# A change to a kernel

A Trainium2 kernel in raw Bass. Each change is traced through the code before it is run; then its result is given, and at the end why.

## The inputs

From the reference program:

~~~python
kernel_name = 'mk_conv_attn_hybrid_d4_conv_nchw128_r4_69c72a'
~~~

The reference program's inputs, by name, type and shape:

~~~text
x: float32 [4, 32, 16, 16]
L0_conv_wq: float32 [4, 32]
L0_conv_bq: float32 [4]
L0_conv_wk: float32 [4, 32]
L0_conv_bk: float32 [4]
L0_conv_wv: float32 [32, 32]
L0_conv_bv: float32 [32]
L0_conv_gamma: float32 [1]
L1_conv_gn_weight: float32 [32]
L1_conv_gn_bias: float32 [32]
L1_conv_w1: float32 [64, 32]
L1_conv_b1: float32 [64]
L1_conv_w2: float32 [32, 64]
L1_conv_b2: float32 [32]
L2_attn_Wq: float32 [32, 32]
L2_attn_Wk: float32 [32, 32]
L2_attn_Wv: float32 [32, 32]
L2_ffn_sigma: float32 [16]
L2_ffn_phi: float32 [1024, 16]
L2_ffn_M_u: float32 [4, 3, 32, 32]
L2_ffn_M_phi_plus: float32 [4, 16, 32, 32]
L2_ffn_M_phi_minus: float32 [4, 16, 32, 32]
L2_ffn_log_weights: float32 [4]
L2_ffn_gumbel: float32 [4]
L3_attn_mask: bool [4, 1024]
L3_attn_wq_w: float32 [512, 32]
L3_attn_wq_b: float32 [512]
L3_attn_wk_w: float32 [512, 32]
L3_attn_wk_b: float32 [512]
L3_attn_wv_w: float32 [512, 32]
L3_attn_wv_b: float32 [512]
L3_attn_dense_w: float32 [32, 512]
L3_attn_dense_b: float32 [32]
L3_ffn_router_w: float32 [32, 8]
L3_ffn_router_b: float32 [8]
L3_ffn_expert_w: float32 [8, 32, 32]
L3_ffn_expert_b: float32 [8, 32]
~~~

## The kernel

This version passes the check below. Parts that the changes do not touch are left out, as marked.

~~~python
from contextlib import ExitStack
import numpy as np
import concourse.bass as bass
from concourse import mybir
B, C, HW = 4, 32, 16
N = HW * HW
P = 128
NH = N // P
PAD = HW + 2
KN = 9
HEADS = 16
HG = HEADS // 4
KF = 16
NRES = 4
# ... lines 15 to 17 left out
TAPS = 3
PH = 4
NA = N // PH
# ... lines 21 to 31 left out
(COL_BQ, COL_BK, COL_GAMMA, COL_BV, COL_GNW, COL_GNB, COL_B1, COL_B2, COL_SIGMA,
# ... lines 33 to 35 left out
TROWS = C // PH
TBLK = TROWS * N
LAGS = NA // 8
C1 = dict(ident=128, center=128, mean=128)
# ... lines 40 to 48 left out
    return out, at
P1, W1 = places(C1)
P2, W2 = places(C2)
# ... lines 52 to 58 stand in the diff
            return ctx.enter_context(nc.sbuf_tensor(name, shape, dt))
        sems = {}
        def s(name):
            if name not in sems:
                sems[name] = ctx.enter_context(nc.semaphore(name))
            return sems[name]
        x_cl = sb("x_cl", [P, N])
        w0_sb = sb("w0_sb", [P, 3, P])
        col = sb("col", [P, NCOL])
        c1_sb = sb("c1_sb", [P, W1])
        c2_sb = sb("c2_sb", [P, W2])
        c3_sb = sb("c3_sb", [P, W3])
        c4_sb = sb("c4_sb", [P, W4])
# ... lines 72 to 77 stand in the diff
        wva_sb = sb("wva_sb", [P, HG, P + 1])
        dwbd_sb = sb("dwbd_sb", [P, HG, P])
        kone_sb = sb("kone_sb", [P, 2])
# ... lines 81 to 84 left out
        center = part(c1_sb, P1, "center")
        meanw = part(c1_sb, P1, "mean")
# ... lines 87 to 113 left out
        rgt = sb("rgt", [P, N])
        pr = sb("pr", [P, B, NH * N])
        pT = sb("pT", [P, B, NH, N])
        x0 = sb("x0", [P, N])
# ... lines 118 to 128 left out
        gy = sb("gy", [P, N])
# ... lines 130 to 136 left out
        sim = sb("sim", [P, NH, KN * B])
        ge = sb("ge", [P, KN - 1, NH, (KN - 1) * B], BF16)
        wts = sb("wts", [P, NH, KN * B])
        wsum = sb("wsum", [P, NH, B])
        wprod = sb("wprod", [P, KN, NH, P])
        enh = sb("enh", [P, N])
        hid = sb("hid", [P, 2, N])
        xe = sb("xe", [P, N])
        x1 = sb("x1", [P, N])
        sq = sb("sq", [P, N])
        rstd = sb("rstd", [P, N])
        xln = sb("xln", [P, N])
        w2_sb = sb("w2_sb", [P, P])
        g2 = sb("g2", [P, N])
        t2 = sb("t2", [P, N])
# ... lines 152 to 165 left out
        ych = sb("ych", [P, N])
        t3 = sb("t3", [P, N])
# ... lines 168 to 193 left out
        ps = ctx.enter_context(nc.psum_tensor("ps", [P, 8, 512], F32))
        def bank(i, lo=0, hi=512):
            return ps[:, i, lo:hi]
# ... lines 197 to 209 left out
        def tap_bank(n):
            return bank(tap_banks[n]).rearrange("p (a q x) -> p a q x", a=LAGS, q=PH)
        def tap_column(g):
            return tap_bank(g // 2)[:, :, :, LAGS * (g % 2):LAGS * (g % 2) + LAGS]
        def new_taps(k, n):
            return gtap[:, k, :, PH:2 * PH, 2 * n:2 * n + 2, :].rearrange("p a q g b -> p a q (g b)")
# ... lines 216 to 225 left out
        def flat(tile):
            return tile[:, :, :].rearrange("p h n -> p (h n)")
        loads = [
            ("in_x", [(x_cl, x)]),
            ("in_b", [(c1_sb, c1)]),
            ("in_phi", [(phi_sb, phi)]),
# ... lines 232 to 238 stand in the diff
        first_loads = [
            ("in_cols", [(col, cols)]),
            ("in_w0", [(w0_sb, w0)]),
        ]
        landed = {name: 16 * len(group) for name, group in loads + first_loads}
# ... lines 244 to 250 left out
        def _(sp):
            for name, group in loads:
                for dst, src in group:
                    sp.dma_start(full(dst), src).then_inc(s(name), 16)
            sp.wait_ge(s("taps_low"), 4)
            for part_rows, parts in ((range(1), (0, 1)), (range(1, PH), (0,)), (range(1, PH), (1,))):
                if part_rows[0]:
                    sp.wait_ge(s("filled"), filled["gtap"])
                    sp.wait_ge(s("taps_late"), parts[0] + 1)
                for r in part_rows:
                    for c in range(PH):
                        src = gtap[32 * c:32 * c + 32, :, :, PH - r:2 * PH - r, :, :].rearrange("p k a q g b -> p k a (q g b)")
                        for k in parts:
                            sp.dma_start(ftap[32 * r:32 * r + 32, k, :, c, :], src[:, k, :, :]).then_inc(s("ftap"), 16)
# ... lines 265 to 268 left out
        def _(pool):
# ... lines 270 to 276 left out
            pool.wait_ge(s("in_cols"), landed["in_cols"])
            pool.wait_ge(s("in_phi"), landed["in_phi"])
            phases = phi_sb[:, :].rearrange("p (q s j) -> p q s j", q=2, s=2)
            step(g.tensor_tensor(phases, phases, col[:, None, COL_SGN:COL_SGN + 2, None].broadcast_to([P, 2, 2, NA]), ALU.mult))
# ... lines 281 to 283 left out
            g.memset(gtap[:, :, 0, 0:PH, :, 0], 0.0).then_inc(s("filled"), 1)
            pool.wait_ge(s("in_b"), landed["in_b"])
            g.tensor_scalar(ident_neg[:, :], ident, -1.0, None, ALU.mult).then_inc(s("filled"), 1)
            pool.wait_ge(s("in_mstu"), landed["in_mstu"])
# ... lines 288 to 290 left out
            step(g.tensor_tensor(muw[:, 0:2, :], muw[:, 0:2, :], muw[:, 2:4, :], ALU.add))
            g.tensor_tensor(mumix[:, :], muw[:, 0, :], muw[:, 1, :], ALU.add).then_inc(s("mumix"), 1)
# ... lines 293 to 298 left out
            for h in range(NH):
                g.tensor_copy(xa[:, h, :, C - 1], col[:, COL_COS + h:COL_COS + h + 1].broadcast_to([P, B]))
                g.tensor_copy(xa[:, h, :, XA - 1], col[:, COL_SIN + h:COL_SIN + h + 1].broadcast_to([P, B])
                              ).then_inc(s("filled"), 1)
            g.tensor_scalar(ident_bn[:, :], ident, -1.0, None, ALU.mult).then_inc(s("filled"), 1)
            pool.wait_ge(s("in_c"), landed["in_c"])
# ... lines 305 to 312 left out
            step(g.tensor_tensor(segw[:, 0:2, :], segw[:, 0:2, :], segw[:, 2:4, :], ALU.add))
            g.tensor_tensor(segm[:, :], segw[:, 0, :], segw[:, 1, :], ALU.add).then_inc(s("segm"), 1)
            pool.wait_ge(s("in_g"), landed["in_g"])
            pool.wait_ge(s("enh"), 1)
            g.tensor_scalar(w3_sb[:, WQ:WE], w3_sb[:, WQ:WE], col[:, COL_ONE:COL_ONE + 1], None, ALU.add
                            ).then_inc(s("w3"), 1)
            for h in range(NH):
                pool.wait_ge(s("xlt"), h + 1)
                src = xlt[:, B * h:B * h + B, 0:C - 1]
                g.tensor_scalar(xa[:, h, :, 0:C - 1], src, col[:, COL_COS + h:COL_COS + h + 1], None, ALU.mult)
                g.tensor_scalar(xa[:, h, :, C:XA - 1], src, col[:, COL_SIN + h:COL_SIN + h + 1], None, ALU.mult
                                ).then_inc(s("xa"), 1)
        @block.scalar
        def _(act):
            a = nc.scalar
            step_count = [0]
            def step(ins):
                step_count[0] += 1
# ... lines 331 to 337 stand in the diff
                step(a.activation(rstd[:, :], var_ps, ACT.Ln, bias=wl[:, 31:32]))
                a.activation(rstd[:, :], rstd[:, :], ACT.Exp, scale=-0.5).then_inc(s("ln_rstd"), 1)
            def token_rstd(nth, centred):
                a.activation(sq4[:, :, :], centred, ACT.Square).then_inc(s("sq4"), 1)
                act.wait_ge(s("var4"), nth)
                step(a.activation(rs4[:, :], rs4[:, :], ACT.Ln, scale=1.0 / C, bias=wl[:, 31:32]))
                a.activation(rs4[:, :], rs4[:, :], ACT.Exp, scale=-0.5).then_inc(s("rs4"), 1)
            def stack_high(nth):
                for h in range(NH):
                    act.wait_ge(s("xlt"), 2 * nth - 1 + h)
                    a.activation(xst[:, B * h:B * h + B, 0:3:2, :],
                                 xlt[:, B * h:B * h + B, None, :].broadcast_to([P, B, 2, C]), ACT.Copy
                                 ).then_inc(s("x_high"), 1)
                act.wait_ge(s("xs_ps"), 2 * nth - 1)
                a.activation(xs[:, 0, :, :].rearrange("p b n -> p (b n)"), bank(7).bitcast(F16)[:, 0:512], ACT.Copy
                             ).then_inc(s("xs_a"), 1)
            def taps_high(n):
                act.wait_ge(s("tap_ps"), n + 1)
                a.activation(new_taps(0, n), tap_bank(n), ACT.Copy
                             ).then_inc(s("taps_high"), 1)
            def taps_low(n):
                act.wait_ge(s("tap_rest"), n + 1)
                a.activation(new_taps(1, n), tap_bank(n), ACT.Copy
                             ).then_inc(s("taps_low"), 1)
            def taps_late(k):
                early, now = gtap[:, k, :, 0:PH, :, :], gtap[:, k, :, PH:2 * PH, :, :]
                act.wait_ge(s("taps_high" if k == 0 else "taps_low"), 4)
                a.activation(early[:, :, :, :, 1:LAGS], now[:, :, :, :, 0:LAGS - 1], ACT.Copy)
                a.activation(early[:, 1:LAGS, :, :, 0], now[:, 0:LAGS - 1, :, :, LAGS - 1], ACT.Copy).then_inc(s("taps_late"), 1)
            for name, group in first_loads:
                for dst, src in group:
                    act.dma_start(full(dst), src).then_inc(s(name), 16)
            a.preload_act_table_set("natural_log_exp_and_others")
            act.wait_ge(s("in_cols"), landed["in_cols"])
            a.activation(wl[:, 16:17], col[:, COL_SIGMA:COL_SIGMA + 1], ACT.Ln).then_inc(s("sig"), 1)
            act.wait_ge(s("sig"), 1)
            a.activation(wl[:, 17:18], wl[:, 16:17], ACT.Exp, scale=0.25).then_inc(s("sig"), 1)
            act.wait_ge(s("lmax"), 1)
            a.activation(wl[:, 4:8], wl[:, 0:4], ACT.Exp, bias=wl[:, 8:9]).then_inc(s("lexp"), 1)
            act.wait_ge(s("qk0"), 2)
            a.activation(k0[:, :], bank(7, 0, N), ACT.Identity, bias=col[:, COL_BK:COL_BK + 1]).then_inc(s("k0"), 1)
            act.wait_ge(s("v0_ps"), 1)
            a.activation(vtok[:, :, :, :].rearrange("p h b c -> p (h b c)"), bank(5, 0, N), ACT.Copy).then_inc(s("v0"), 1)
            act.wait_ge(s("gbv"), 1)
            a.activation(xg[:, :], x_cl[:, :], ACT.Identity, bias=wl[:, 30:31]).then_inc(s("xg"), 1)
            for b in range(B):
                act.wait_ge(s("nmax0"), b + 1)
                for h in range(NH):
                    ins = a.activation(pr[:, b, N * h:N * h + N], sc_bank[:, b, h, :], ACT.Exp,
# ... lines 387 to 389 left out
            a.activation(pT[:, 3, 1, :], bank(3, 0, N), ACT.Copy).then_inc(s("pT0_b"), 1)
            act.wait_ge(s("rex_ps"), 1)
            a.activation(rgt[:, :], bank(4, 0, N), ACT.Copy, scale=col[:, COL_GAMMA:COL_GAMMA + 1]).then_inc(s("rgt"), 1)
# ... lines 393 to 397 left out
            a.activation(rs[:, 1:2], rs[:, 0:1], ACT.Exp, scale=-0.5).then_inc(s("gn_rstd"), 1)
# ... lines 399 to 402 left out
            for dx in range(3):
                a.activation(y3[:, dx, :, :], yp[:, :, dx:dx + HW], ACT.Copy).then_inc(s("y3"), 1)
# ... lines 405 to 408 left out
            a.activation(sums[:, :], bank(4, 0, N), ACT.Copy).then_inc(s("sums"), 1)
# ... lines 410 to 412 left out
            step(a.activation(flat(nt), flat(n2), ACT.Ln, scale=float(2 ** 40)))
            a.activation(flat(rn), flat(nt), ACT.Exp, scale=-0.5, bias=wl[:, 29:30]).then_inc(s("rn0"), 1)
            act.wait_ge(s("cnt"), 2)
            a.activation(cnt_bf[:, :], cnt[:, :], ACT.Identity, bias=wl[0:B, 32:33]).then_inc(s("cnt_bf"), 1)
# ... lines 417 to 422 stand in the diff
            step(a.activation(gmu[:, 4:5], gmu[:, 3:4], ACT.Exp, scale=-0.5))
            step(a.activation(gmu[:, 5:6], gmu[:, 4:5], ACT.Copy, scale=col[:, COL_GNW:COL_GNW + 1]))
            a.activation(gy[:, :].rearrange("p (r c) -> p r c", c=HW), shifted(yp, 0, 0), ACT.Identity,
                         scale=gmu[:, 5:6], bias=col[:, COL_GNB:COL_GNB + 1]).then_inc(s("gy"), 1)
            taps_late(1)
# ... lines 428 to 435 stand in the diff
            for b in range(B):
                act.wait_ge(s("nmax2"), b + 1)
                for h in range(NH):
                    ins = a.activation(pr[:, b, 128 * h:128 + 256 * h], bank(b, 128 * h, 128 + 256 * h), ACT.Exp,
                                       bias=nmax[:, h, b:b + 1], accum_out=psum[:, h, b:b + 1])
                ins.then_inc(s("p2"), 1)
            act.wait_ge(s("pT2_ps"), 4)
# ... lines 443 to 455 stand in the diff
                act.wait_ge(s("qk3_ps"), t + 1)
                if t >= 4:
                    act.wait_ge(s("qk3"), t - 3)
                a.activation(ee[:, t % 4, :], bank(t % 4), ACT.Exp, bias=wl[:, 28:29]).then_inc(s("qk3_exp"), 1)
                if t in (7, 11):
                    p = (t - 7) // 4
                    act.wait_ge(s("kxt_ps"), p + 1)
                    a.activation(kxt[:, p, :], bank(4 + p), ACT.Copy).then_inc(s("kxt"), 1)
                if t in (13, 15):
                    p = (t - 13) // 2
                    act.wait_ge(s("kvd_ps"), p + 1)
                    for b in (2 * p, 2 * p + 1):
                        a.activation(kvd[:, b, :, :], bank(6 + b % 2, 0, HG * KV).rearrange("p (g n) -> p g n", g=HG), ACT.Copy
                                     ).then_inc(s("kvd"), 1)
            for bp in range(2):
                act.wait_ge(s("rT_ps"), 2 * bp + 2)
                a.activation(rT[:, bp, :], bank(4 + bp, 0, 128).bitcast(BF16), ACT.Copy).then_inc(s("rT"), 1)
# ... lines 473 to 476 left out
            a.activation(lx[:, :, :], lx[:, :, :], ACT.Exp).then_inc(s("lexp4"), 1)
            for h in range(NH):
                act.wait_ge(s("fin_ps"), h + 1)
                a.activation(x_out[:, 128 * h:128 * h + 128].rearrange("p (r n) -> p r n", r=2),
                             ps[:, 4 + 2 * h:6 + 2 * h, 0:64], ACT.Identity,
                             bias=col[:, COL_DB:COL_DB + 1]).then_inc(s("x_out"), 1)
        @block.vector
        def _(dve):
            v = nc.vector
            chain_count = [0]
            def small(ins):
# ... lines 488 to 497 stand in the diff
                dve.wait_ge(s("rs4"), nth)
                for h in range(NH):
                    gs = slice(B * h, B * h + B)
                    v.tensor_tensor(xlt[:, gs, :], centred[:, gs, :], rs4[:, gs, None].broadcast_to([P, B, C]), ALU.mult
                                    ).then_inc(s("xlt"), 1)
                for h in range(NH):
                    gs = slice(B * h, B * h + B)
                    dve.wait_ge(s("x_high"), 2 * nth - 1 + h)
                    v.tensor_tensor(xst[:, gs, 1, :], xlt[:, gs, :], xst[:, gs, 0, :], ALU.subtract
                                    ).then_inc(s("x_low"), 1)
            def stack_second(nth):
                dve.wait_ge(s("xs_ps"), 2 * nth)
# ... lines 510 to 515 left out
            dve.wait_ge(s("in_cols"), landed["in_cols"])
            v.tensor_tensor(wl[:, 30:31], col[:, COL_GAMMA:COL_GAMMA + 1], col[:, COL_BV:COL_BV + 1], ALU.mult
                            ).then_inc(s("gbv"), 1)
            small(v.tensor_tensor(wl[:, 0:4], col[:, COL_LOGW:COL_LOGW + 4], col[:, COL_GUMBEL:COL_GUMBEL + 4], ALU.add))
            v.tensor_reduce(wl[:, 8:9], wl[:, 0:4], AX, ALU.max, negate=True).then_inc(s("lmax"), 1)
            dve.wait_ge(s("lexp"), 1)
            small(v.tensor_reduce(wl[:, 9:10], wl[:, 4:8], AX, ALU.add))
# ... lines 523 to 526 left out
            small(v.scalar_tensor_tensor(out=hard, in0=soft, scalar=wl[:, 11:12], in1=col[:, COL_FIRST:COL_FIRST + 4],
# ... lines 528 to 531 left out
            v.tensor_scalar(q0[:, :], bank(4, 0, N), col[:, COL_BQ:COL_BQ + 1], float(C) ** -0.5, ALU.add, ALU.mult
                            ).then_inc(s("q0"), 1)
            small(v.tensor_tensor(mix, hard, soft, ALU.subtract))
            small(v.tensor_tensor(mix, mix, soft, ALU.add))
            small(v.tensor_tensor(wl[:, 24:28], mix, col[:, COL_RES:COL_RES + 4], ALU.mult))
            small(v.tensor_reduce(wl[:, 13:14], wl[:, 24:28], AX, ALU.add))
# ... lines 538 to 552 left out
            dve.wait_ge(s("rgt"), 1)
            v.tensor_tensor(gy[:, :], bank(6, 0, N), rgt[:, :], ALU.mult).then_inc(s("x0a"), 1)
# ... lines 555 to 579 left out
            small(v.tensor_scalar(dstat[:, 3:4], dstat[:, 2:3], 1e-8, None, ALU.add))
# ... lines 581 to 586 left out
            v.tensor_scalar(cnt[:, :], cnt[:, :], 7.0, MAGIC, ALU.mult, ALU.add).then_inc(s("cnt"), 1)
            dve.wait_ge(s("rn0"), 1)
            small(v.scalar_tensor_tensor(out=flat(nt), in0=flat(n2), scalar=-0.5, in1=flat(rn), op0=ALU.mult, op1=ALU.mult))
            small(v.tensor_tensor(flat(nt), flat(nt), flat(rn), ALU.mult))
            small(v.scalar_tensor_tensor(out=flat(n2), in0=flat(nt), scalar=1.5, in1=flat(rn), op0=ALU.add, op1=ALU.mult))
            small(v.tensor_tensor(by_row(near), sums_of(1), by_row(n2), ALU.mult))
            v.tensor_tensor(sim[:, :, :].rearrange("p h (k b) -> p h k b", b=B),
                            near[:, :, :].rearrange("p h (k b) -> p h k b", b=B),
                            n2[:, :, None, 4 * B:5 * B].broadcast_to([P, NH, KN, B]), ALU.mult).then_inc(s("sim"), 1)
# ... lines 596 to 598 left out
            dve.wait_ge(s("simexp"), 1)
            dve.wait_ge(s("rank_ps"), 1)
            small(v.scalar_tensor_tensor(out=wts[:, :, :], in0=rank_ps, scalar=0.5, in1=wts[:, :, :],
                                         op0=ALU.is_le, op1=ALU.mult))
            small(v.tensor_reduce(wsum[:, :, :], wts[:, :, :].rearrange("p h (k b) -> p h b k", b=B), AX, ALU.add))
            small(v.reciprocal(wsum[:, :, :], wsum[:, :, :]))
            wkb = wts[:, :, :].rearrange("p h (k b) -> p h k b", b=B)
# ... lines 606 to 616 left out
                                    wkb[:, :, 4, :, None].broadcast_to([P, NH, B, C]), ALU.mult).then_inc(s("wprod"), 1)
            dve.wait_ge(s("att1_ps"), 1)
            dve.wait_ge(s("gy"), 1)
# ... lines 620 to 633 stand in the diff
                dve.wait_ge(s("s2"), b + 1)
                v.tensor_reduce(nmax[:, 0, b:b + 1], bank(b, 0, 128), AX, ALU.max, negate=True)
                v.tensor_reduce(nmax[:, 1, b:b + 1], bank(b, 128, 384), AX, ALU.max, negate=True).then_inc(s("nmax2"), 1)
            for b in range(B):
# ... lines 638 to 640 left out
                dve.wait_ge(s("pT2_ps"), b + 1)
                cols_b = 384 if b < 3 else N
                v.tensor_copy(pT[:, b, :, :].rearrange("p h n -> p (h n)")[:, 0:cols_b], bank(turned[b], 0, cols_b)
# ... lines 644 to 656 stand in the diff
            v.tensor_tensor(u4[:, 1, :, :].rearrange("p b (h a) -> p h b a", h=2),
                            bank(7, 0, 256).rearrange("p (h b a) -> p h b a", h=2, b=B),
                            u4[:, 0, :, :].rearrange("p b (h a) -> p h b a", h=2), ALU.subtract).then_inc(s("u4"), 1)
            dve.wait_ge(s("whi"), 1)
            v.scalar_tensor_tensor(out=wst[:, :], in0=w3_sb[:, :], scalar=col[:, COL_WL:COL_WL + 1], in1=whi[:, :],
                                   op0=ALU.mult, op1=ALU.add).then_inc(s("wst"), 1)
            dve.wait_ge(s("w2h_ps"), 1)
            w2p = bank(1).rearrange("p (h e) -> p h e", h=HEADS)
            v.tensor_scalar(w2h[:, :, 0:C], w2p, col[:, COL_MCOS:COL_MCOS + 1], None, ALU.mult)
            v.tensor_scalar(w2h[:, :, C:2 * C], w2p, col[:, COL_MSIN:COL_MSIN + 1], None, ALU.mult)
            v.tensor_copy(w2h[:, :, XA:KV], kone_sb[:, None, :].broadcast_to([P, HEADS, 2])).then_inc(s("w2h"), 1)
            dve.wait_ge(s("segm"), 1)
            dve.wait_ge(s("y_ps"), 1)
            for k in range(2):
                v.tensor_tensor(ys[:, k, :, :, :], bank(0, N * k, N * k + N).rearrange("p (b h a) -> p h b a", b=B, h=2),
# ... lines 672 to 684 stand in the diff
                dve.wait_ge(s("kvd"), 2 * bp + 2)
                v.tensor_tensor(ksb[:, 2 * HG * bp:2 * HG * bp + 2 * HG, 0:8].rearrange("p g (k t) -> p g k t", t=2),
                                kvd[:, 2 * bp:2 * bp + 2, :, XA:KV].rearrange("p b g t -> p (b g) t")[
                                    :, :, None, :].broadcast_to([P, 2 * HG, 4, 2]),
                                col[:, None, COL_KVM:COL_KVM + 4, None].broadcast_to([P, 2 * HG, 4, 2]), ALU.mult
# ... lines 690 to 704 left out
            dve.wait_ge(s("in_g"), landed["in_g"])
# ... lines 706 to 734 left out
            normalise_stack(2, bank(4, 0, N).rearrange("p (g c) -> p g c", c=C))
            stack_second(2)
            dve.wait_ge(s("rout_ps"), 1)
            dve.wait_ge(s("in_g"), landed["in_g"])
# ... lines 739 to 755 left out
            small(v.tensor_reduce(lm[:, :], lx[:, :, :], AX, ALU.add))
# ... lines 757 to 760 left out
            for h in range(NH):
                for e in range(0, NE, 2):
                    src = sc_bank[:, :, h, C * e:C * e + 2 * C].rearrange("p b (e c) -> p e b c", e=2)
                    v.tensor_tensor(eprod[:, e:e + 2, h, :].rearrange("p e (b c) -> p e b c", b=B), src,
# ... lines 765 to 767 left out
        def _(pe):
            t = nc.tensor
            def keep_clock(n, free):
                for _ in range(n):
# ... lines 772 to 782 stand in the diff
                        mm = t.matmul(ps[32 * b:32 * b + 32, k, 128 * h:128 * h + 128],
                                      psum[:, h, b:b + 1].broadcast_to([P, C]), ident, start=(h == 0), stop=True,
                                      tile_position=(0, 32 * b), skip_group_check=True)
                mm.then_inc(s("rex_ps"), 1)
            def turn_stack(nth):
                for h in range(NH):
                    pe.wait_ge(s("x_low"), 2 * nth - 1 + h)
                    for b in range(B):
                        g = B * h + b
                        mm = t.transpose(bank(7 - h).bitcast(F16)[:, 128 * b:128 * b + 128],
# ... lines 793 to 803 stand in the diff
            pe.wait_ge(s("in_w0"), landed["in_w0"])
            for k in range(2):
# ... lines 806 to 813 left out
            for h in range(NH):
                for b in range(B):
                    mm = t.matmul(sc_bank[:, b, h, :], strip(q0, b, 128 * h, 128 * h + 128, DQ), strip(k0, b, rows=DQ),
                                  start=(h == 0), stop=True, skip_group_check=True)
                    if h == 1:
                        mm.then_inc(s("s0"), 1)
            def tap_half(g):
                t.matmul(tap_column(g), mstu_sb[:, 128 * g:128 * g + 128],
                         phim[:, :].rearrange("p (q a b) -> p a q b", q=PH, a=LAGS), start=(g % 2 == 0), stop=False, skip_group_check=True)
# ... lines 823 to 825 left out
            def tap_recent(n):
                t.matmul(tap_bank(n)[:, 0, 0:TAPS, 0::LAGS], ident,
                         mumix[:, 6 * n:6 * n + 6].rearrange("p (g l) -> p l g", g=2), start=False, stop=False,
                         skip_group_check=True).then_inc(s("tap_ps"), 1)
            def tap_rest(n):
                pe.wait_ge(s("taps_high"), n + 1)
                t.matmul(tap_bank(n), ident_neg[:, :], new_taps(0, n),
                         start=False, stop=True, skip_group_check=True).then_inc(s("tap_rest"), 1)
            pe.wait_ge(s("in_b"), landed["in_b"])
            pe.wait_ge(s("v0"), 1)
            pe.wait_ge(s("in_mstu"), landed["in_mstu"])
# ... lines 837 to 845 left out
            def attend0(b, m):
                return t.matmul(ps[32 * b:32 * b + 32, 6, 0:N], vtok[:, m, b, :], pT[:, b, m, :],
                                start=(m == 0), stop=(m == 1), tile_position=(0, 32 * b), skip_group_check=True)
# ... lines 849 to 876 left out
            pe.wait_ge(s("in_c"), landed["in_c"])
            def laplace(n):
                dy, dx = ((0, 0), (0, 1), (0, -1), (1, 0), (-1, 0))[n]
                rows, cols = slice(max(0, -dy), HW - max(0, dy)), slice(max(0, -dx), HW - max(0, dx))
                src = yp[:, 1 + rows.start + dy:1 + rows.stop + dy, 1 + cols.start + dx:1 + cols.stop + dx]
                dst = ps[0:C, 4, 0:N].rearrange("p (r c) -> p r c", c=HW)[:, rows, cols]
                mm = t.matmul(dst, lapc if n == 0 else lapn, src, start=(n == 0), stop=(n == 4), tile_position=(0, 0),
                              skip_group_check=True)
                if n == 4:
                    mm.then_inc(s("lap_ps"), 1)
            def channel_sum(n, k, src):
                q, j = 1 + k // 3, 3 * n + k % 3
                return t.matmul(ps[C * q:C * q + C, 4, 0:N], slide[:, C - B - B * j:2 * C - B - B * j], src,
                                start=(n == 0 and k % 3 == 0), stop=(n == 1), tile_position=(0, C * q),
                                skip_group_check=True)
# ... lines 892 to 910 left out
            t.matmul(gpair_ps, pairw, gme[:, :], start=True, stop=True, skip_group_check=True).then_inc(s("gpair_ps"), 1)
# ... lines 912 to 932 left out
            t.matmul(rank_ps, ident_bf[:, :], rank9_bf[:, :], start=True, stop=False, skip_group_check=True)
            for d in range(1, KN):
                pe.wait_ge(s("ge"), d)
                pairs = ge[:, d - 1, :, 0:(KN - d) * B]
                t.matmul(rank_ps[:, :, d * B:KN * B], ident_bf[:, :], pairs, start=False, stop=False, skip_group_check=True)
                t.matmul(rank_ps[:, :, 0:(KN - d) * B], ident_bn[:, :], pairs, start=False, stop=False,
                         skip_group_check=True)
            pe.wait_ge(s("cnt_bf"), 1)
            for h in range(NH):
                mm = t.matmul(rank_ps, cnt_bf[:, 128 * h:128 * h + 128], counts_bf[:, h, :], start=False, stop=(h == 1),
# ... lines 943 to 949 stand in the diff
                for h in range(NH):
                    for r in range(2):
                        for q in range(2):
                            mm = t.matmul(ps[64 * q:64 * q + 64, 4 + 2 * r, 64 * h:64 * h + 64],
                                          wprod[64 * r:64 * r + 64, n, h, 64 * q:64 * q + 64],
# ... lines 955 to 975 stand in the diff
                for k in range(2):
                    t.matmul(bank(b, 256 * k, 256 * k + 128), ident_bf[:, :], causal_bf[:, :], start=(k == 0), stop=False,
                             skip_group_check=True)
            keep_clock(8, 7)
            pe.wait_ge(s("ln_xln"), 1)
            t.matmul(bank(4, 0, N), w2_sb[:, :], xln[:, :], start=True, stop=True).then_inc(s("g2_ps"), 1)
            for h in range(NH):
                mm = t.matmul(bank(7, 128 * h, 128 * h + 128), xln[:, 128 * h:128 * h + 128], wqkv2_sb[:, 2, :],
                              start=(h == 0), stop=True, skip_group_check=True)
            mm.then_inc(s("v2_ps"), 1)
            pe.wait_ge(s("g2"), 1)
            for b in range(B):
                t.matmul(bank(b, 0, 128), strip(g2, b, 0, 128), strip(xln, b, 0, 128), start=False, stop=False,
                         skip_group_check=True)
            for b in range(B):
                t.matmul(bank(b, 128, 384), strip(g2, b, 128, 256), strip(xln, b), start=False, stop=True,
                         skip_group_check=True).then_inc(s("s2"), 1)
# ... lines 993 to 999 left out
                mm.then_inc(s("pT2_ps"), 1)
            def attend2(b, m):
# ... lines 1002 to 1009 stand in the diff
            pe.wait_ge(s("prob2"), 1)
            spread_sums(5)
            for b in range(3):
                attend2(b, 1)
            pe.wait_ge(s("pT2"), 4)
# ... lines 1015 to 1023 stand in the diff
                mm = t.matmul(bank(1, 128 * g, 128 * g + 128), wva_sb[:, g, 0:P], dwbd_sb[:, g, :], start=True, stop=True)
            mm.then_inc(s("w2h_ps"), 1)
            keep_clock(6, 2)
# ... lines 1027 to 1030 left out
            pe.wait_ge(s("ftap"), 2 * 16 * PH * PH)
# ... lines 1032 to 1035 left out
            def taps_by_both(j):
                return t.matmul(yv[:, :, :, j:NA], lag(0, j), u4[:, :, :, 0:NA - j], start=False,
                                stop=(j == NA - 1), skip_group_check=True)
            def rest_by_high(j):
                return t.matmul(yv[:, 0, :, j:NA], lag(1, j), u4[:, 0, :, 0:NA - j], start=False, stop=False,
                                skip_group_check=True)
            pe.wait_ge(s("u4"), 1)
            t.matmul(yv[:, 0, :, :], lag(0, 0), u4[:, 0, :, :], start=True, stop=False, skip_group_check=True)
# ... lines 1044 to 1046 left out
            t.matmul(yv[:, 1, :, :], lag(0, 0), u4[:, 1, :, :], start=False, stop=False, skip_group_check=True)
            for j in range(1, NA):
                if early <= NA - j:
# ... lines 1050 to 1056 stand in the diff
                pe.wait_ge(s("ys"), k + 1)
                for h in range(2):
                    mm = t.matmul(bank(1, 128 * h, 128 * h + 128), ys[:, k, h, :, :].rearrange("p b a -> p (b a)"), by_channel,
                                  start=(k == 0 and h == 0), stop=(k == 1), skip_group_check=True)
# ... lines 1061 to 1069 stand in the diff
            pe.wait_ge(s("filled"), filled["ones_bf"])
            def key_values(p):
                pe.wait_ge(s("qk3"), 4 * p + 4)
                for h in range(NH):
# ... lines 1074 to 1076 left out
                    for e in range(2):
                        mm = t.matmul(ps[XA * e:XA * e + XA, 4 + p, :], xa[:, h, 2 * p + e, :], kf[:, 2 * p + e, h, :],
                                      start=(h == 0), stop=(h == NH - 1), tile_position=(0, XA * e), skip_group_check=True)
                mm.then_inc(s("kxt_ps"), 1)
            def fold_values(p):
# ... lines 1082 to 1084 left out
                for hd in range(HEADS):
                    q = 32 * (hd % 4)
                    for e in range(2):
                        mm = t.matmul(ps[q:q + 32, 6 + e, KV * (hd // 4):KV * (hd // 4) + KV],
                                      kxt[XA * e:XA * e + XA, p, 32 * hd:32 * hd + 32], w2h[XA * e:XA * e + XA, hd, :],
                                      start=True, stop=True, tile_position=(XA * e, q), skip_group_check=True)
# ... lines 1091 to 1122 left out
            for bp in range(2):
                pe.wait_ge(s("kvd"), 4)
                pe.wait_ge(s("in_g"), landed["in_g"])
                t.matmul(bank(7 - bp, 0, 4 * HEADS), ident, eps, start=True, stop=False, skip_group_check=True)
                pe.wait_ge(s("dcs"), bp + 1)
                for h in range(NH):
                    for b in (2 * bp, 2 * bp + 1):
                        c0 = HEADS * (2 * h + b % 2)
                        mm = t.matmul(bank(7 - bp, c0, c0 + HEADS), dcs[:, b, 128 * h:128 * h + 128], seld,
                                      start=False, stop=True, skip_group_check=True)
                mm.then_inc(s("dent_ps"), 1)
            keep_clock(5, 0)
# ... lines 1135 to 1153 left out
            for bp in range(2):
# ... lines 1155 to 1157 left out
                    t.transpose(o, r3[:, h, 2 * bp:2 * bp + 2, :].rearrange("p b n -> p (b n)"), ident_bf[:, :]
                                ).then_inc(s("rT_ps"), 1)
                if bp == 0:
# ... lines 1161 to 1166 stand in the diff
            for h in range(NH):
                t.matmul(bank(4, 128 * h, 128 * h + 128), col[:, COL_DB:COL_DB + 1].broadcast_to([P, P]), center,
                         start=False, stop=False, skip_group_check=True)
            keep_clock(2, 6)
# ... lines 1171 to 1177 left out
            for bp in range(2):
                pe.wait_ge(s("ycs"), bp + 1)
                for h in range(NH):
                    c0 = 128 * h + 64 * bp
                    mm = t.matmul(bank(4, c0, c0 + 64), ycs[:, bp, 128 * h:128 * h + 128], selyc, start=False, stop=True,
                                  skip_group_check=True)
            mm.then_inc(s("xc4_ps"), 1)
            keep_clock(10, 0)
# ... lines 1186 to 1199 left out
            t.matmul(rank8_ps, ident_bf[:, :], rank8_bf[:, :].rearrange("p (g e) -> p g e", e=NE), start=True, stop=False,
                     skip_group_check=True)
            for d in range(1, NE):
                pe.wait_ge(s("ge4"), d)
                pairs = ge4[:, d - 1, :, 0:NE - d]
                t.matmul(rank8_ps[:, :, d:NE], ident_bf[:, :], pairs, start=False, stop=False, skip_group_check=True)
                mm = t.matmul(rank8_ps[:, :, 0:NE - d], ident_bn[:, :], pairs, start=False, stop=(d == NE - 1),
                              skip_group_check=True)
            mm.then_inc(s("rank8_ps"), 1)
            def tokens_so_far(h):
                for r in range(2):
                    lo = 128 * h + 64 * r
                    t.matmul(bank(4 + 2 * h + r, 0, 64), ident, t3[:, lo:lo + 64], start=True, stop=False,
                             skip_group_check=True)
# ... lines 1214 to 1238 left out
def constants():
# ... lines 1240 to 1242 left out
    c1 = np.concatenate([eye, eye - ones / f(C), ones / f(C)], 1)
# ... lines 1244 to 1253 left out
    c2 = np.concatenate([
# ... lines 1255 to 1263 left out
    c3 = np.concatenate([np.broadcast_to(seg.reshape(1, -1), (P, NRES * NA)), selr.reshape(P, -1)], 1)
# ... lines 1265 to 1276 left out
    return dict(
        c1=c1, c2=c2, c3=c3, c4=c4,
        kone=kone,
        cols=dict(cos=np.cos(pos).reshape(NH, P).T, sin=np.sin(pos).reshape(NH, P).T,
# ... lines 1281 to 1291 left out
def kernel(**inputs):
# ... lines 1293 to 1299 left out
    kc = k.pop("cols")
# ... lines 1301 to 1304 left out
    def wpad(m):
        return _np.concatenate([m.T, _np.zeros((C, C - m.shape[0]), m.dtype)], 1)
    def row(v):
        return _np.broadcast_to(v.reshape(1, -1), (P, v.size))
    cols = _np.concatenate([
# ... lines 1310 to 1315 left out
    w0 = _np.stack([blocks(wpad(a["L0_conv_wq"])), blocks(wpad(a["L0_conv_wk"])), blocks(a["L0_conv_wv"].T)], 1)
    wqkv2 = _np.stack([blocks(a["L2_attn_Wq"]), blocks(a["L2_attn_Wk"]), blocks(a["L2_attn_Wv"].T)], 1)
    m1, m2 = blocks(a["L1_conv_w1"].T), blocks(a["L1_conv_w2"].T)
    mstu = _np.stack([a["L2_ffn_M_phi_plus"], a["L2_ffn_M_phi_minus"]], 1)
    mstu = mstu.reshape(P, C, PH, TROWS).transpose(0, 3, 2, 1).reshape(P, C * C)
    phi = _np.tile(a["L2_ffn_phi"][:N].reshape(NA, PH, KF).transpose(2, 1, 0).reshape(KF, N), (2 * NRES, 1))
    mu = a["L2_ffn_M_u"].reshape(NRES, TAPS, C, PH, TROWS).transpose(3, 2, 0, 4, 1).reshape(P, NRES, 8 * TAPS)
    wv = _np.concatenate([a["L3_attn_wv_w"][:, 0:C - 1], a["L3_attn_wv_b"][:, None]], 1)
    wva = _np.concatenate([wv] * 4 + [a["L3_attn_wv_w"][:, C - 1:C]], 1).reshape(HG, P, P + 1).transpose(1, 0, 2)
    dw = a["L3_attn_dense_w"].T.reshape(HG, 4, 32, C)
# ... lines 1326 to 1328 left out
    weights3 = _np.concatenate([a["L3_attn_wq_w"].T, a["L3_attn_wk_w"].T,
                                a["L3_ffn_expert_w"].transpose(1, 0, 2).reshape(C, NE * C), a["L3_ffn_router_w"]], 1)
    biases3 = _np.concatenate([a["L3_attn_wq_b"], a["L3_attn_wk_b"], a["L3_ffn_expert_b"].reshape(-1),
                               a["L3_ffn_router_b"]])[None, :]
# ... lines 1333 to 1339 stand in the diff
    for name, v in arrays.items():
        v = _np.ascontiguousarray(v)
# ... lines 1342 to 1344 left out
    build(nc, out=o, **args)
    r = _run(nc, [feeds], core_ids=[0])
    return r.results[0]["out_0"].reshape(B, C, HW, HW)
~~~

## The check

Each version is built for the chip and then run in the instruction-level simulator with its race detector on. The run must end, and the outputs must be finite and agree with the reference within bounds. A version can fail by a data race, a semaphore race, a deadlock, NaN or inf, wrong values, a read of memory that it has not written, or a refusal by the build. The simulator fills memory that was never written with NaN and refuses most reads of bytes that still belong to an earlier tile.

## Change 1, to the kernel above

~~~diff
--- before.py
+++ after.py
@@ -52,7 +52,7 @@
 P3, W3 = places(C3)
 P4, W4 = places(C4)
 WQ, WK, WE, WR, W3S = 0, 512, 1024, 1024 + NE * C, 1024 + NE * C + NE
-def build(nc, x, w0, cols, c1, c2, c3, wqkv2, wmlp1, wmlp2, mstu, phi, mu,
+def build(nc, x, w0, cols, c1, c2, c3, wqkv2, wmlp1, wmlp2, wmlp2t, mstu, phi, mu,
           wva, dwbd, kone, w3, c4, out):
     with ExitStack() as ctx:
         def sb(name, shape, dt=F32):
@@ -72,6 +72,8 @@
         wqkv2_sb = sb("wqkv2_sb", [P, 3, P])
         wmlp1_sb = sb("wmlp1_sb", [P, 2, P])
         wmlp2_sb = sb("wmlp2_sb", [P, 2, P])
+        wmlp2t_sb = sb("wmlp2t_sb", [P, 2, P])
+        cw2_sb = sb("cw2_sb", [P, 2, P])
         mstu_sb = sb("mstu_sb", [P, C * C])
         phi_sb = sb("phi_sb", [P, N])
         mu_sb = sb("mu_sb", [P, NRES, 8 * TAPS])
@@ -232,7 +234,7 @@
             ("in_mstu", [(mstu_sb, mstu), (mu_sb, mu)]),
             ("in_c", [(c2_sb, c2), (c3_sb, c3)]),
             ("in_d", [(wqkv2_sb, wqkv2)]),
-            ("in_e", [(wmlp1_sb, wmlp1), (wmlp2_sb, wmlp2)]),
+            ("in_e", [(wmlp1_sb, wmlp1), (wmlp2_sb, wmlp2), (wmlp2t_sb, wmlp2t)]),
             ("in_f", [(wva_sb, wva), (dwbd_sb, dwbd), (kone_sb, kone)]),
             ("in_g", [(w3_sb, w3), (c4_sb, c4)]),
         ]
@@ -331,7 +333,7 @@
                 ins.then_inc(s("act_step"), 1)
                 act.wait_ge(s("act_step"), step_count[0])
             def ln_tail(nth, center_ps, var_ps):
-                act.wait_ge(s("ln_center"), 2 * nth - 1)
+                act.wait_ge(s("ln_center"), nth)
                 a.activation(sq[:, :], center_ps, ACT.Square).then_inc(s("ln_sq"), 1)
                 act.wait_ge(s("ln_var"), nth)
                 act.wait_ge(s("eps_ready"), 1)
@@ -417,6 +419,9 @@
             taps_low(3)
             act.wait_ge(s("sim"), 1)
             a.activation(flat(wts), flat(sim), ACT.Exp).then_inc(s("simexp"), 1)
+            act.wait_ge(s("w2_ps"), 1)
+            a.activation(cw2_sb[:, :, :].rearrange("p j n -> p (j n)"), bank(6, 0, 2 * P), ACT.Copy)
+            a.activation(w2_sb[:, :], bank(6, 256, 256 + P), ACT.Copy, scale=float(C) ** -0.5).then_inc(s("w2"), 1)
             taps_late(0)
             act.wait_ge(s("gpair_ps"), 1)
             step(a.activation(gmu[:, 3:4], gpair_ps, ACT.Ln, bias=wl[:, 31:32]))
@@ -428,8 +433,6 @@
             act.wait_ge(s("hid_ps"), 1)
             act.wait_ge(s("in_e"), landed["in_e"])
             a.activation(hid[:, 0, :], bank(4, 0, N), ACT.Relu, bias=col[:, COL_B1:COL_B1 + 1]).then_inc(s("hid_a"), 1)
-            act.wait_ge(s("w2_ps"), 1)
-            a.activation(w2_sb[:, :], bank(6, 0, P), ACT.Copy, scale=float(C) ** -0.5).then_inc(s("w2"), 1)
             ln_tail(1, bank(6, 0, N), bank(6, 256, 512))
             act.wait_ge(s("v2_ps"), 1)
             a.activation(vtok[:, :, :, :].rearrange("p h b c -> p (h b c)"), bank(7, 0, N), ACT.Copy).then_inc(s("v2"), 1)
@@ -443,13 +446,13 @@
             a.activation(pT[:, 3, 1, 0:128], bank(2, 0, 128), ACT.Copy).then_inc(s("pT2_b"), 1)
             act.wait_ge(s("rex_ps"), 2)
             a.activation(rgt[:, :], bank(5, 0, N), ACT.Copy).then_inc(s("rgt"), 1)
-            ln_tail(2, bank(6, 0, N), bank(6, 256, 512))
+            ln_tail(2, bank(3, 0, N), bank(3, 256, 512))
             act.wait_ge(s("u4_ps"), 2)
             a.activation(u4[:, 0, :, :].rearrange("p b (h a) -> p h b a", h=2),
                          bank(7, 0, 256).rearrange("p (h b a) -> p h b a", h=2, b=B), ACT.Copy).then_inc(s("u4"), 1)
             act.wait_ge(s("w3"), 1)
             a.activation(whi[:, :], w3_sb[:, :], ACT.Copy, scale=col[:, COL_WS:COL_WS + 1]).then_inc(s("whi"), 1)
-            act.wait_ge(s("tc_ps"), 2)
+            act.wait_ge(s("tc_ps"), 1)
             token_rstd(1, bank(6, 0, N).rearrange("p (g c) -> p g c", c=C))
             stack_high(1)
             for t in range(16):
@@ -488,10 +491,9 @@
                 chain_count[0] += 1
                 ins.then_inc(s("small"), 1)
                 dve.wait_ge(s("small"), chain_count[0])
-            def ln_apply(nth, out_ap):
-                dve.wait_ge(s("ln_center"), 2 * nth)
+            def ln_apply(nth, k, out_ap):
                 dve.wait_ge(s("ln_rstd"), nth)
-                v.tensor_tensor(out_ap, bank(5, 0, N), rstd[:, :], ALU.mult).then_inc(s("ln_xln"), 1)
+                v.tensor_tensor(out_ap, bank(k, 0, N), rstd[:, :], ALU.mult).then_inc(s("ln_xln"), 1)
             def normalise_stack(nth, centred):
                 dve.wait_ge(s("sq4"), nth)
                 v.tensor_reduce(rs4[:, :], sq4[:, :, :], AX, ALU.add).then_inc(s("var4"), 1)
@@ -620,14 +622,15 @@
             v.tensor_tensor(by_half(enh), ps[:, 4:7:2, 0:128].rearrange("p r (h n) -> p h r n", h=NH), by_half(gy), ALU.add
                             ).then_inc(s("enh"), 1)
             dve.wait_ge(s("enh"), 1)
-            small(v.tensor_tensor(xe[:, :], enh[:, :], x0[:, :], ALU.add))
+            v.scalar_tensor_tensor(out=xe[:, :], in0=enh[:, :], scalar=col[:, COL_B2:COL_B2 + 1], in1=x0[:, :],
+                                   op0=ALU.add, op1=ALU.add).then_inc(s("xe"), 1)
             dve.wait_ge(s("hid_ps"), 2)
             v.tensor_scalar(hid[:, 1, :], bank(0, 0, N), col[:, COL_B1:COL_B1 + 1], 0.0, ALU.add, ALU.max
                             ).then_inc(s("hid_b"), 1)
             dve.wait_ge(s("mlp_ps"), 1)
-            v.scalar_tensor_tensor(out=x1[:, :], in0=bank(5, 0, N), scalar=col[:, COL_B2:COL_B2 + 1], in1=xe[:, :],
-                                   op0=ALU.add, op1=ALU.add).then_inc(s("x1"), 1)
-            ln_apply(1, xln[:, :])
+            dve.wait_ge(s("xe"), 1)
+            v.tensor_tensor(x1[:, :], bank(5, 0, N), xe[:, :], ALU.add).then_inc(s("x1"), 1)
+            ln_apply(1, 6, xln[:, :])
             dve.wait_ge(s("g2_ps"), 1)
             v.tensor_copy(g2[:, :], bank(4, 0, N)).then_inc(s("g2"), 1)
             for b in range(B):
@@ -644,13 +647,14 @@
                               ).then_inc(s("pT2"), 1)
             dve.wait_ge(s("o2"), 1)
             dve.wait_ge(s("rgt"), 2)
-            small(v.tensor_tensor(gy[:, :], bank(6, 0, N), rgt[:, :], ALU.mult))
+            v.tensor_tensor(gy[:, :], bank(6, 0, N), rgt[:, :], ALU.mult).then_inc(s("t2"), 1)
+            dve.wait_ge(s("t2"), 1)
             v.tensor_tensor(t2[:, :], x1[:, :], gy[:, :], ALU.add).then_inc(s("t2"), 1)
             dve.wait_ge(s("in_f"), landed["in_f"])
             wvx = wva_sb[:, :, 0:P].rearrange("p g (k c) -> p g k c", c=C)[:, :, :, 0:C - 1]
             v.tensor_tensor(wvx, wvx, wva_sb[:, :, P:P + 1, None].broadcast_to([P, HG, B, C - 1]), ALU.subtract
                             ).then_inc(s("wvx"), 1)
-            ln_apply(2, xln[:, :])
+            ln_apply(2, 3, xln[:, :])
             dve.wait_ge(s("ln_xln"), 2)
             v.transpose(xtr[:, :, :, :], xln[:, :].rearrange("p (h a r) -> p h r a", h=2, r=PH)).then_inc(s("xtr"), 1)
             dve.wait_ge(s("u4"), 1)
@@ -672,13 +676,11 @@
                                 segm[:, :].rearrange("p (h a) -> p h a", h=2)[:, :, None, :].broadcast_to([P, 2, B, NA // 2]),
                                 ALU.mult).then_inc(s("ys"), 1)
             dve.wait_ge(s("z_ps"), 2)
-            small(v.transpose(ych[:, :].rearrange("p (h r a) -> p h r a", h=2, r=PH),
-                              bank(1, 0, N).rearrange("p (h e r) -> p h r e", h=2, r=PH)))
-            v.tensor_tensor(t3[:, :].rearrange("p (h a r) -> p h a r", h=2, r=PH),
-                            t2[:, :].rearrange("p (h a r) -> p h a r", h=2, r=PH),
-                            ych[:, :].rearrange("p (h r a) -> p h a r", h=2, r=PH), ALU.add).then_inc(s("t3"), 1)
-            dve.wait_ge(s("tc_ps"), 4)
-            normalise_stack(1, bank(5, 0, N).rearrange("p (g c) -> p g c", c=C))
+            v.transpose(ych[:, :].rearrange("p (h a r) -> p h r a", h=2, r=PH),
+                        bank(1, 0, N).rearrange("p (h e r) -> p h r e", h=2, r=PH)).then_inc(s("ych"), 1)
+            dve.wait_ge(s("ych"), 1)
+            v.tensor_tensor(t3[:, :], t2[:, :], ych[:, :], ALU.add).then_inc(s("t3"), 1)
+            normalise_stack(1, bank(6, 0, N).rearrange("p (g c) -> p g c", c=C))
             stack_second(1)
             dve.wait_ge(s("filled"), filled["ksb"])
             def key_sums(bp):
@@ -772,11 +774,10 @@
                     t.matmul(bank(free), ones_bf[:, 0:P], ones_bf[:, :], start=True, stop=True)
             def strip(tile, b, lo=0, hi=N, rows=32):
                 return tile[32 * b:32 * b + rows, lo:hi]
-            def ln_matmuls(nth, src):
-                for k in (6, 5):
-                    t.matmul(bank(k, 0, N), center, src, start=True, stop=True).then_inc(s("ln_center"), 1)
+            def ln_variance(nth, k):
                 pe.wait_ge(s("ln_sq"), nth)
-                t.matmul(bank(6, 256, 512), meanw, sq[:, :], start=True, stop=True).then_inc(s("ln_var"), 1)
+                t.matmul(bank(k, 256, 512), meanw, sq[:, :], start=True, stop=True, skip_group_check=True
+                         ).then_inc(s("ln_var"), 1)
             def spread_sums(k):
                 for h in range(NH):
                     for b in range(B):
@@ -793,11 +794,12 @@
                                          xst[:, g, :, :].rearrange("p k c -> p (k c)"), ident_hf[:, :])
                     mm.then_inc(s("xs_ps"), 1)
                 pe.wait_ge(s("xs_a"), nth)
-            def centre_tokens(src):
-                for k in (6, 5):
-                    for h in range(NH):
-                        t.matmul(bank(k, 128 * h, 128 * h + 128), src[:, 128 * h:128 * h + 128], center,
-                                 start=True, stop=True).then_inc(s("tc_ps"), 1)
+            def centre_tokens(src, last):
+                for h in range(NH):
+                    mm = t.matmul(bank(6, 128 * h, 128 * h + 128), src[:, 128 * h:128 * h + 128], center,
+                                  start=(h == 0 and not last), stop=last, skip_group_check=True)
+                if last:
+                    mm.then_inc(s("tc_ps"), 1)
             pe.wait_ge(s("filled"), filled["ones_bf"])
             keep_clock(8, 0)
             pe.wait_ge(s("in_x"), landed["in_x"])
@@ -943,7 +945,14 @@
                               skip_group_check=True)
             mm.then_inc(s("rank_ps"), 1)
             pe.wait_ge(s("taps_low"), 4)
-            keep_clock(5, 6)
+            keep_clock(3, 6)
+            pe.wait_ge(s("in_e"), landed["in_e"])
+            for j in range(2):
+                t.matmul(bank(6, 128 * j, 128 * j + 128), wmlp2t_sb[:, j, :], center, start=True, stop=True,
+                         skip_group_check=True)
+            pe.wait_ge(s("in_d"), landed["in_d"])
+            t.matmul(bank(6, 256, 256 + P), wqkv2_sb[:, 0, :], wqkv2_sb[:, 1, :], start=True, stop=True,
+                     skip_group_check=True).then_inc(s("w2_ps"), 1)
             for k in range(KN):
                 pe.wait_ge(s("wprod"), k + 1)
                 n = (0, 1, 2, 3, 7, 8, 4, 5, 6)[k]
@@ -955,21 +964,21 @@
                                           ident[64 * r:64 * r + 64, 64 * r:64 * r + 64], start=(k == 0 and h == 0),
                                           stop=(k == KN - 1), tile_position=(64 * r, 64 * q), skip_group_check=True)
             mm.then_inc(s("att1_ps"), 1)
-            pe.wait_ge(s("in_e"), landed["in_e"])
             pe.wait_ge(s("enh"), 1)
             for j in range(2):
                 t.matmul(bank(4 - 4 * j, 0, N), wmlp1_sb[:, j, :], enh[:, :], start=True, stop=True
                          ).then_inc(s("hid_ps"), 1)
-            pe.wait_ge(s("in_d"), landed["in_d"])
-            t.matmul(bank(6, 0, P), wqkv2_sb[:, 0, :], wqkv2_sb[:, 1, :], start=True, stop=True,
-                     skip_group_check=True).then_inc(s("w2_ps"), 1)
-            pe.wait_ge(s("hid_a"), 1)
-            t.matmul(bank(5, 0, N), wmlp2_sb[:, 0, :], hid[:, 0, :], start=True, stop=False)
-            pe.wait_ge(s("hid_b"), 1)
-            t.matmul(bank(5, 0, N), wmlp2_sb[:, 1, :], hid[:, 1, :], start=False, stop=True).then_inc(s("mlp_ps"), 1)
-            pe.wait_ge(s("x1"), 1)
             pe.wait_ge(s("w2"), 1)
-            ln_matmuls(1, x1[:, :])
+            pe.wait_ge(s("xe"), 1)
+            t.matmul(bank(6, 0, N), center, xe[:, :], start=True, stop=False, skip_group_check=True)
+            for j in range(2):
+                pe.wait_ge(s("hid_b" if j else "hid_a"), 1)
+                mm = t.matmul(bank(6, 0, N), cw2_sb[:, j, :], hid[:, j, :], start=False, stop=(j == 1), skip_group_check=True)
+            mm.then_inc(s("ln_center"), 1)
+            for j in range(2):
+                mm = t.matmul(bank(5, 0, N), wmlp2_sb[:, j, :], hid[:, j, :], start=(j == 0), stop=(j == 1))
+            mm.then_inc(s("mlp_ps"), 1)
+            ln_variance(1, 6)
             pe.wait_ge(s("filled"), filled["causal_bf"])
             pe.wait_ge(s("filled"), filled["ident_bf"])
             for b in range(B):
@@ -1002,8 +1011,11 @@
                 return t.matmul(ps[32 * b:32 * b + 32, 6, 128 * m:N], vtok[:, m, b, :],
                                 pT[:, b, :, :].rearrange("p h n -> p (h n)")[:, 256 * m:256 + 128 * m],
                                 start=(m == 0), stop=(m == 1), tile_position=(0, 32 * b), skip_group_check=True)
+            keep_clock(5, 6)
             for b in range(B):
                 turn2(b)
+                if b < 3:
+                    keep_clock(1, 6)
             pe.wait_ge(s("pT2"), 3)
             for b in range(3):
                 attend2(b, 0)
@@ -1015,9 +1027,14 @@
             attend2(3, 0)
             pe.wait_ge(s("pT2_b"), 1)
             attend2(3, 1).then_inc(s("o2"), 1)
-            keep_clock(7, 0)
+            keep_clock(3, 0)
+            pe.wait_ge(s("x1"), 1)
+            t.matmul(bank(3, 0, N), center, x1[:, :], start=True, stop=False, skip_group_check=True)
+            keep_clock(2, 0)
             pe.wait_ge(s("t2"), 1)
-            ln_matmuls(2, t2[:, :])
+            t.matmul(bank(3, 0, N), center, gy[:, :], start=False, stop=True, skip_group_check=True
+                     ).then_inc(s("ln_center"), 1)
+            ln_variance(2, 3)
             pe.wait_ge(s("in_f"), landed["in_f"])
             pe.wait_ge(s("wvx"), 1)
             for g in range(HG):
@@ -1050,7 +1067,8 @@
                     rest_by_high(NA - j)
                 mm = taps_by_both(j)
             mm.then_inc(s("y_ps"), 1)
-            keep_clock(2, 2)
+            pe.wait_ge(s("t2"), 2)
+            centre_tokens(t2, False)
             pe.wait_ge(s("w2h"), 1)
             by_channel = ident.rearrange("p (c q g) -> p c g q", c=PH, q=PH)
             for k in range(2):
@@ -1061,9 +1079,9 @@
                     if k == 1:
                         mm.then_inc(s("z_ps"), 1)
             keep_clock(4, 2)
-            pe.wait_ge(s("t3"), 1)
+            pe.wait_ge(s("ych"), 1)
             pe.wait_ge(s("filled"), filled["ident_hf"])
-            centre_tokens(t3)
+            centre_tokens(ych, True)
             keep_clock(8, 2)
             turn_stack(1)
             pe.wait_ge(s("wst"), 1)
@@ -1161,6 +1179,7 @@
                     pe.wait_ge(s("rT"), 1)
                     for n in range(4):
                         spread(n)
+            pe.wait_ge(s("t3"), 1)
             for h in range(NH):
                 t.matmul(bank(4, 128 * h, 128 * h + 128), t3[:, 128 * h:128 * h + 128], center,
                          start=(h == 0), stop=False, skip_group_check=True)
@@ -1333,7 +1352,8 @@
     w3 = _np.concatenate([weights3] * 3 + [biases3, biases3, _np.zeros((C - 2, W3S), f)])
     arrays = dict(
         x=a["x"].reshape(P, N), w0=w0, cols=cols, c1=k["c1"], c2=k["c2"], c3=k["c3"], c4=k["c4"], wqkv2=wqkv2,
-        wmlp1=m1.reshape(P, 2, P), wmlp2=m2.reshape(2, P, P).transpose(1, 0, 2), mstu=mstu, phi=phi,
+        wmlp1=m1.reshape(P, 2, P), wmlp2=m2.reshape(2, P, P).transpose(1, 0, 2),
+        wmlp2t=m2.T.reshape(P, 2, P), mstu=mstu, phi=phi,
         mu=mu, wva=wva, dwbd=dwbd.reshape(P, HG, P), kone=k["kone"], w3=w3)
     nc = _bacc.Bacc("TRN2", target_bir_lowering=False, num_devices=1)
     feeds, args = {}, {}
~~~

### Trace

1. The hunks, in order.
 - `build` takes `wmlp2t`. There are new SBUF tiles `wmlp2t_sb` and `cw2_sb`, [P, 2, P] fp32, 1024 bytes per partition each. `in_e` carries three loads, and its target comes from `landed`.
 - `ln_tail` waits `ln_center >= nth`.
 - ACT: the `w2_ps` wait moves up to just after `simexp`. It copies bank 6 columns 0:256 to `cw2_sb` and 256:384 to `w2_sb`, then increments `w2`.
 - ACT: the old `w2` copy goes; the second LN reads bank 3; `tc_ps` is awaited at 1.
 - DVE: `ln_apply(nth, k, ...)` reads bank 6, then bank 3. `xe` now includes COL_B2 and has its own semaphore. `t2` counts 1 for `gy` and 2 for `t2`. `ych` is transposed directly into (h a r) order. `normalise_stack(1)` reads bank 6.
 - PE: `ln_variance` replaces `ln_matmuls`; `centre_tokens` accumulates in two calls on bank 6.
 - PE: after `keep_clock(3, 6)`, three matmuls into bank 6 make `cw2` and `w2`, before the `wprod` loop.
 - PE: the MLP section centres `xe` plus the hidden part in bank 6; LN 2 centres `x1` plus `gy` in bank 3.
 - PE: some `keep_clock` calls move, and a `t3` wait is added before the bank 4 matmuls.
 - Host: `wmlp2t=m2.T.reshape(P, 2, P)`.

2. Space and loads. The growth is 2048 bytes per partition, small. `landed["in_e"]` becomes 16 * 3 = 48, and the PE waits for 48 before reading `wmlp2t_sb`. The ACT still waits for it too before the first ReLU. This closes.

3. Algebra of `cw2`. `wmlp2_sb[p, j, m]` is m2[128j+p, m]. `wmlp2t_sb[c, j, k]` is m2[128j+k, c]. The matmul with `wmlp2t_sb[:, j, :]` as stationary and `center` moving gives sum over c of m2[128j+k, c] * center[c, m], which is the lhsT needed for `hid`. With `xe` holding enh + b2 + x0, bank 6 becomes center @ (MLP + xe), that is center @ x1. The values agree.

4. The three early matmuls all use `start=True` in bank 6, in columns 0:128, 128:256 and 256:384. Does a later start destroy an earlier result? The Trainium skill's PSUM page says that `first_mm` clears bits, not data, and nothing accumulates here. The data stays.

5. Who else uses bank 6 around them? Before them the PE itself wrote bank 6 with `keep_clock(3, 6)`, in the place where `keep_clock(5, 6)` stood, so no new earlier reader appears. After them comes the `wprod` loop: `mm = t.matmul(ps[64 * q:64 * q + 64, 4 + 2 * r, 64 * h:64 * h + 64], ...)`. For r=0 this is bank 4. For r=1 it is bank 6. With q=0,1 and h=0,1 the loop covers all 128 partitions and columns 0:128 of bank 6. That is exactly the j=0 half of the `cw2` source.

6. Does anything make that loop wait for the ACT read `a.activation(cw2_sb..., bank(6, 0, 2 * P), ACT.Copy)`? The ACT read is signalled first by `w2`, on the following activation. The PE's `pe.wait_ge(s("w2"), 1)` stands after the whole `wprod` loop and after `hid_ps`. Inside the loop the only wait is `pe.wait_ge(s("wprod"), k + 1)`.

7. Could `wprod` order it indirectly? DVE produces it after `dve.wait_ge(s("simexp"), 1)` and `rank_ps`. On ACT the `simexp` increment is on the Exp before the `cw2` copy, so reaching it says nothing of the copy. The ACT increments that follow the copy, up to the wait for `hid_ps`, are `w2`, those of `taps_late`, `act_step` and `gy`. The printed DVE code waits for `gy` after the last `wprod`. Lines 606 to 616 are left out, but they are not changed, and in the earlier version `w2` depended on `hid_ps`, hence on `enh` and on `wprod`; a `w2` wait there would have been a cycle. No printed line closes the gap.

8. Trip k=0: PE issues the three matmuls, `w2_ps` becomes 1, and `wprod` reaches 1 after the DVE chain of rank compare, reduce, reciprocal and products. PE then writes bank 6 columns 0:64 with `start=True` (h=0). ACT may still be at the Exp's successor, or delayed by its wait on `w2_ps`: if `in_e` or `in_d` lands late, PE runs the new matmuls when `wprod` may already be 1, and goes directly to the write while ACT has only just been released. The trip's r=1 matmuls then overwrite bytes that ACT reads. The same happens at k=4 and k=8, whatever has been read by then. The PSUM page also says that two engines in one bank and quadrant at once raise a collision. This is an unordered read against write on the same bytes.

9. The remaining places. MLP: bank 6 is rewritten after `w2 >= 1` and after `xe >= 1`, which follows the DVE's `enh` read of banks 4 and 6. `ln_variance(1, 6)` writes columns 256:512 after `ln_sq`, when ACT has finished the Square. `ln_apply(1, 6)` waits `ln_rstd`. `keep_clock(5, 6)` comes after `ln_xln >= 1`. All ordered.

10. LN 2 in bank 3: it follows `pT2 >= 4` and `pT2_b >= 1`, so the turned and score reads are done. The `gy` part waits `t2 >= 1`, `x1` waits `x1 >= 1`. `t2` is incremented only by DVE in order, so neither threshold is ambiguous. Values: center @ (x1 + gy) is center @ t2.

11. `centre_tokens(t2, False)` on bank 6 waits `t2 >= 2`, after the DVE's read of bank 6 for `gy`. Only h=0 starts; h=1 finds clear bits and overwrites; the `ych` call adds. `tc_ps` reaches 1, as ACT expects. `ych` in (h a r) order equals what the old add permuted, and `t3` is now awaited before its matmuls. No deadlock is visible: `w2_ps` on PE needs `taps_low >= 4`, which ACT gives before it waits for `w2_ps`.

12. Weighing: the arithmetic and later reuse hold up. The one fault is the ACT evacuation of bank 6 columns 0:256 against the attention matmuls in columns 0:128 of bank 6, with the `w2` wait placed too late. The lack of order is present on every schedule, though timing may often leave values right. The race detector is expected to report it first.

Verdict before the run: it fails with a data race (chance of passing: 13 in 100).

### Result

The version failed with a data race.

~~~text
PsumBankConflict: PSUM bank conflict (core 0): PE WRITE(ps) and the earlier Activation READ(ps) both use PSUM bank 6, partitions 0-31, and nothing orders them: the earlier instruction is Activation instruction #40 and engine PE is only synchronized with Activation instructions through #38.
Prior Instruction I-232 : ACT Activation out=[dt.float32@w2_sb_set:[[128, 128], [1, 128]]] in=[dt.float32@ps_set+3328:[[4096, 128], [1, 128]], 0, 0.1767766952966369, 0] func=ActivationFunctionType.Copy  update:S[w2]++1
Current Instruction I-907 :  PE Matmult out=[dt.float32@ps_set+3072:[[4096, 64], [1, 64]]] in=[dt.float32@c1_sb_set+24640:[[384, 64], [1, 64]], dt.float32@wprod_set+147456:[[2304, 64], [1, 64]]] start_tensor_calc=True stop_tensor_calc=False tile_size=(64, 64) tile_position=(64, 0) 
~~~

## Trying a fix

Step 6 names this fault. Activation #40 is the `w2_sb` copy: 3328 is bank 6, column 256. PE instruction I-907 starts at 3072, column 0, in the `wprod` loop; #38 is likely `simexp`. Only awaiting `w2` before the loop covers both copies.

~~~diff
--- before.py
+++ after.py
@@ -954,4 +954,5 @@
             t.matmul(bank(6, 256, 256 + P), wqkv2_sb[:, 0, :], wqkv2_sb[:, 1, :], start=True, stop=True,
                      skip_group_check=True).then_inc(s("w2_ps"), 1)
+            pe.wait_ge(s("w2"), 1)
             for k in range(KN):
                 pe.wait_ge(s("wprod"), k + 1)
~~~

With `w2` at 1, both ACT reads of bank 6 have ended before any `wprod` matmul. No cycle shows: ACT needs only `simexp` behind it and `w2_ps`, which PE raises before the new wait. The later `w2` wait becomes redundant. Counts and space stay as they are. The remaining risk is a second conflict hidden by this one, in the new bank 3 or bank 6 uses; none shows in the printed lines. Chance of passing: 87 in 100.

The patched version passed the check.

The run confirms that the `w2` wait before the loop clears the reported conflict and that no second failure follows under the check; the patched version was not run on a chip. The patch cures the fault. "Only awaiting `w2` before the loop" is too strong: the wait could stand inside it, before the first r=1 matmul. As placed, it also orders the first bank 4 matmuls after the copies, which the fault does not require.

## Why change 1 failed

The rule is the PSUM skill page's: two engines are kept apart by bank and quadrant, not by address. Before the change, the product was issued after the loop, and `w2` was awaited before `ln_matmuls(1, x1[:, :])` used the bank again.

A chip could be harmed if the accesses coincide or the write comes first (not run): colliding readers get wrong data, and columns 0:128 can be overwritten before `cw2_sb` is copied.

The trace in hindsight. Steps 5 to 7 reached the cause. The message settles step 7's doubt about the left-out lines 606 to 616, and the patched version's pass bears out the later reuse that steps 9 to 11 accepted, as far as the check goes.
Step 12 is too narrow: "The one fault is the ACT evacuation of bank 6 columns 0:256". The `w2_sb` read of columns 256:384 is equally unordered, and it is the read reported. Step 8 had stated the bank and quadrant rule that covers it, but tied its account to "bytes that ACT reads".

To carry over. When a product is moved ahead of a loop and parked in a PSUM bank, list every bank and quadrant the loop writes and find the wait that puts each evacuating read there before the loop's first write there or, for disjoint columns, before its first, after its last, or between two of its writes there with waits on both sides.
